# Reordered node-tick hand-off: ScalarE staging copies and TensorE tick entry in the per-tile projection and routing pipeline

A Trainium2 kernel in raw Bass, reviewed for correctness before it was run.

## The reference

~~~python
import numpy as np
import jax
import jax.numpy as jnp
def _softmax(x, axis=-1):
    return jax.nn.softmax(x, axis=axis)
def _gelu(x):
    return jax.nn.gelu(x, approximate=True)
def _silu(x):
    return jax.nn.silu(x)
def _sigmoid(x):
    return jax.nn.sigmoid(x)
def _layernorm(x, axis=-1, eps=1e-05):
    m = jnp.mean(x, axis=axis, keepdims=True)
    v = jnp.var(x, axis=axis, keepdims=True)
    return (x - m) / jnp.sqrt(v + eps)
def _scatter_add(tgt, idx, src, axis=0):
    return tgt.at[idx].add(src)
def _segment_sum(src, seg, n):
    return jax.ops.segment_sum(src, seg, n)
kernel_name = 'mk_gnn_resnorm_d1_gnn_r8_608c05'
def setup_inputs(seed: int=0):
    np.random.seed(seed)
    _w = jnp.asarray
    def _rec_inputs():
        import jax
        import jax.numpy as jnp
        _gk = jax.random.key(seed)
        x = -0.0002928 + 1 * jax.random.normal(jax.random.fold_in(_gk, 1), (6250, 256), jnp.float32)
        src = jax.random.randint(jax.random.fold_in(_gk, 2), (200000,), 0, 6250, jnp.int32)
        dst = jnp.minimum((6250 * jax.random.uniform(jax.random.fold_in(_gk, 3), (200000,)) ** 2.0).astype(jnp.int32), 49999)
        _o = jnp.argsort(dst, stable=True)
        src = src[_o]
        dst = dst[_o]
        return (x, src, dst)
    x, src, dst = _rec_inputs()
    def _L0_gnn_setup():
        import jax, jax.numpy as jnp
        import numpy as np
        N_NODES = 2048
        N_EDGES = 32768
        D_IN = 256
        D = 256
        H = 512
        E = 64
        TOP_K = 2
        CAP = 1024
        BN_EPS = 1e-05
        def _moe_ff(x, Wg, bg, w1, b1, w2, b2):
            N = x.shape[0]
            logits = x @ Wg + bg
            vals, idx = jax.lax.top_k(logits, TOP_K)
            gates = jax.nn.softmax(vals, axis=-1)
            e_flat = idx.reshape(-1)
            g_flat = gates.reshape(-1)
            tok = jnp.arange(N * TOP_K) // TOP_K
            order = jnp.argsort(e_flat)
            e_s, tok_s, g_s = (e_flat[order], tok[order], g_flat[order])
            counts = jnp.bincount(e_flat, length=E)
            offs = jnp.concatenate([jnp.zeros((1,), counts.dtype), jnp.cumsum(counts)[:-1]])
            rank = jnp.arange(N * TOP_K) - offs[e_s]
            valid = rank < CAP
            slot = jnp.where(valid, e_s * CAP + rank, E * CAP)
            buf = jnp.zeros((E * CAP + 1, D), x.dtype).at[slot].set(x[tok_s])
            h = buf[:E * CAP].reshape(E, CAP, D)
            h1 = jax.nn.gelu(jnp.einsum('ecd,edh->ech', h, w1) + b1[:, None, :], approximate=False)
            h2 = jnp.einsum('ech,ehd->ecd', h1, w2) + b2[:, None, :]
            out_buf = h2.reshape(E * CAP, D)
            y_s = jnp.where(valid[:, None], out_buf[jnp.minimum(slot, E * CAP - 1)], 0.0)
            return jnp.zeros((N, D), x.dtype).at[tok_s].add(g_s[:, None] * y_s)
        def _forward(feats, W_gc, b_gc, W_res, b_res, Wg, bg, w1, b1, w2, b2, gamma, beta, src, dst):
            n = feats.shape[0]
            ones = jnp.ones((src.shape[0],), feats.dtype)
            deg_out = jnp.clip(jax.ops.segment_sum(ones, src, num_segments=n), 1.0)
            deg_in = jnp.clip(jax.ops.segment_sum(ones, dst, num_segments=n), 1.0)
            h = feats * jax.lax.rsqrt(deg_out)[:, None]
            m = jax.ops.segment_sum(h[src], dst, num_segments=n) * jax.lax.rsqrt(deg_in)[:, None]
            gc = m @ W_gc + b_gc
            x = gc + (feats @ W_res + b_res)
            core = _moe_ff(x, Wg, bg, w1, b1, w2, b2)
            y = x + core
            mean = jnp.mean(y, axis=0)
            var = jnp.mean((y - mean) ** 2, axis=0)
            return (y - mean) * jax.lax.rsqrt(var + BN_EPS) * gamma + beta
        key = jax.random.key(seed)
        ks = jax.random.split(key, 16)
        s = lambda d: 1.0 / np.sqrt(d)
        inp = {'feats': jax.random.normal(ks[0], (N_NODES, D_IN), jnp.float32), 'W_gc': jax.random.normal(ks[1], (D_IN, D), jnp.float32) * s(D_IN), 'b_gc': jnp.zeros((D,), jnp.float32), 'W_res': jax.random.normal(ks[2], (D_IN, D), jnp.float32) * s(D_IN), 'b_res': jnp.zeros((D,), jnp.float32), 'Wg': jax.random.normal(ks[3], (D, E), jnp.float32) * s(D), 'bg': jnp.zeros((E,), jnp.float32), 'w1': jax.random.normal(ks[4], (E, D, H), jnp.float32) * s(D), 'b1': jnp.zeros((E, H), jnp.float32), 'w2': jax.random.normal(ks[5], (E, H, D), jnp.float32) * s(H), 'b2': jnp.zeros((E, D), jnp.float32), 'gamma': jnp.ones((D,), jnp.float32), 'beta': jnp.zeros((D,), jnp.float32), 'src': jax.random.randint(ks[6], (N_EDGES,), 0, N_NODES), 'dst': jax.random.randint(ks[7], (N_EDGES,), 0, N_NODES)}
        return inp
    _L0_gnn_all = _L0_gnn_setup()
    _L0_gnn_in = {k: v for k, v in _L0_gnn_all.items() if k in ('W_gc', 'b_gc', 'W_res', 'b_res', 'Wg', 'bg', 'w1', 'b1', 'w2', 'b2', 'gamma', 'beta')}
    del _L0_gnn_all
    return {'x': x, 'src': src, 'dst': dst, 'L0_gnn_W_gc': _L0_gnn_in['W_gc'], 'L0_gnn_b_gc': _L0_gnn_in['b_gc'], 'L0_gnn_W_res': _L0_gnn_in['W_res'], 'L0_gnn_b_res': _L0_gnn_in['b_res'], 'L0_gnn_Wg': _L0_gnn_in['Wg'], 'L0_gnn_bg': _L0_gnn_in['bg'], 'L0_gnn_w1': _L0_gnn_in['w1'], 'L0_gnn_b1': _L0_gnn_in['b1'], 'L0_gnn_w2': _L0_gnn_in['w2'], 'L0_gnn_b2': _L0_gnn_in['b2'], 'L0_gnn_gamma': _L0_gnn_in['gamma'], 'L0_gnn_beta': _L0_gnn_in['beta']}
def reference(x, src, dst, L0_gnn_W_gc, L0_gnn_b_gc, L0_gnn_W_res, L0_gnn_b_res, L0_gnn_Wg, L0_gnn_bg, L0_gnn_w1, L0_gnn_b1, L0_gnn_w2, L0_gnn_b2, L0_gnn_gamma, L0_gnn_beta):
    import jax
    import jax.numpy as jnp
    def _L0_gnn_ref(feats, W_gc, b_gc, W_res, b_res, Wg, bg, w1, b1, w2, b2, gamma, beta, src, dst):
        import jax, jax.numpy as jnp
        import numpy as np
        N_NODES = 2048
        N_EDGES = 32768
        D_IN = 256
        D = 256
        H = 512
        E = 64
        TOP_K = 2
        CAP = 1024
        BN_EPS = 1e-05
        def _moe_ff(x, Wg, bg, w1, b1, w2, b2):
            N = x.shape[0]
            logits = x @ Wg + bg
            vals, idx = jax.lax.top_k(logits, TOP_K)
            gates = jax.nn.softmax(vals, axis=-1)
            e_flat = idx.reshape(-1)
            g_flat = gates.reshape(-1)
            tok = jnp.arange(N * TOP_K) // TOP_K
            order = jnp.argsort(e_flat)
            e_s, tok_s, g_s = (e_flat[order], tok[order], g_flat[order])
            counts = jnp.bincount(e_flat, length=E)
            offs = jnp.concatenate([jnp.zeros((1,), counts.dtype), jnp.cumsum(counts)[:-1]])
            rank = jnp.arange(N * TOP_K) - offs[e_s]
            valid = rank < CAP
            slot = jnp.where(valid, e_s * CAP + rank, E * CAP)
            buf = jnp.zeros((E * CAP + 1, D), x.dtype).at[slot].set(x[tok_s])
            h = buf[:E * CAP].reshape(E, CAP, D)
            h1 = jax.nn.gelu(jnp.einsum('ecd,edh->ech', h, w1) + b1[:, None, :], approximate=False)
            h2 = jnp.einsum('ech,ehd->ecd', h1, w2) + b2[:, None, :]
            out_buf = h2.reshape(E * CAP, D)
            y_s = jnp.where(valid[:, None], out_buf[jnp.minimum(slot, E * CAP - 1)], 0.0)
            return jnp.zeros((N, D), x.dtype).at[tok_s].add(g_s[:, None] * y_s)
        def _forward(feats, W_gc, b_gc, W_res, b_res, Wg, bg, w1, b1, w2, b2, gamma, beta, src, dst):
            n = feats.shape[0]
            ones = jnp.ones((src.shape[0],), feats.dtype)
            deg_out = jnp.clip(jax.ops.segment_sum(ones, src, num_segments=n), 1.0)
            deg_in = jnp.clip(jax.ops.segment_sum(ones, dst, num_segments=n), 1.0)
            h = feats * jax.lax.rsqrt(deg_out)[:, None]
            m = jax.ops.segment_sum(h[src], dst, num_segments=n) * jax.lax.rsqrt(deg_in)[:, None]
            gc = m @ W_gc + b_gc
            x = gc + (feats @ W_res + b_res)
            core = _moe_ff(x, Wg, bg, w1, b1, w2, b2)
            y = x + core
            mean = jnp.mean(y, axis=0)
            var = jnp.mean((y - mean) ** 2, axis=0)
            return (y - mean) * jax.lax.rsqrt(var + BN_EPS) * gamma + beta
        return _forward(feats, W_gc, b_gc, W_res, b_res, Wg, bg, w1, b1, w2, b2, gamma, beta, src, dst)
    x = _layernorm(x + _L0_gnn_ref(x, L0_gnn_W_gc, L0_gnn_b_gc, L0_gnn_W_res, L0_gnn_b_res, L0_gnn_Wg, L0_gnn_bg, L0_gnn_w1, L0_gnn_b1, L0_gnn_w2, L0_gnn_b2, L0_gnn_gamma, L0_gnn_beta, src, dst), axis=-1)
    return x
_drawn_inputs = setup_inputs
def setup_inputs(seed=0):
    import zlib
    import numpy as np
    out = dict(_drawn_inputs(seed))
    spreads = {'L0_gnn_b_gc': (0.0, 0.1),
     'L0_gnn_b_res': (0.0, 0.1),
     'L0_gnn_bg': (0.0, 0.1),
     'L0_gnn_b1': (0.0, 0.1),
     'L0_gnn_b2': (0.0, 0.1),
     'L0_gnn_gamma': (1.0, 0.2),
     'L0_gnn_beta': (0.0, 0.1)}
    factors = {}
    for name, (base, spread) in spreads.items():
        noise = np.random.default_rng([zlib.crc32(name.encode()), seed]).standard_normal(out[name].shape)
        drawn = base * np.exp(spread * noise) if base else spread * noise
        out[name] = jnp.asarray(drawn.astype(out[name].dtype))
    for name, factor in factors.items():
        out[name] = (out[name] * factor).astype(out[name].dtype)
    return out
~~~

## The kernel before

This version passed the check below.

Parts that the change does not touch are left out, as marked.

~~~python
import concourse.bass as bass
from concourse import mybir
from contextlib import ExitStack
F32 = mybir.dt.float32
BF16 = mybir.dt.bfloat16
I32 = mybir.dt.int32
U32 = mybir.dt.uint32
I16 = mybir.dt.int16
ALU = mybir.AluOpType
ACT = mybir.ActivationFunctionType
AX = mybir.AxisListType
P = 128
N, D, EDGES = 6250, 256, 200000
H, EX, TOPK, CAP = 512, 64, 2, 1024
BN_EPS = LN_EPS = 1e-5
NT = -(-N // P)
LAST = N - (NT - 1) * P
NPAD = NT * P
EB = -(-EDGES // (P * P))
EFULL = EDGES // P
ETAIL = EDGES - EFULL * P
CPG = 8
COLS = EB * P
GCOLS = COLS // CPG
RING = 6
HOTS = 2
GROUPS = -(-EDGES // (P * CPG))
STEPS = -(-GROUPS // RING)
LASTQ = GROUPS - (STEPS - 1) * RING
LASTJ = -(-EDGES // P) - (GROUPS - 1) * CPG
HB = 32
HQ = 2
SLOTCH = CAP // P
SC = EX * SLOTCH
MAIN = 3
TG = 7
NB = NT // TG
PAD_SRC = NPAD - 1
PAD_DST = 50 * P
UNUSED = 1.0e6
DVE_NORMS = 4
DK, HK = D // P, H // P
LO = P
HI = NPAD // LO
HBATCH = -(-(-(-EDGES // P)) // HB)
def graph_moe_kernel(nc, x, src, dst, W_gc, b_gc, W_res, b_res, Wg, bg, w1, b1, w2, b2, gamma, beta, out):
    ctx = ExitStack()
    with ctx:
        def sb(name, shape, dt=F32):
            return ctx.enter_context(nc.sbuf_tensor(name, shape, dt))
        def sem(name):
            return ctx.enter_context(nc.semaphore(name))
        table = nc.dram_tensor("table", (NPAD, D), F32, kind="Internal").ap()
        nodes = nc.dram_tensor("nodes", (NPAD, D), F32, kind="Internal").ap()
        y2 = nc.dram_tensor("y2", (TOPK * NPAD, D), F32, kind="Internal").ap()
        xs = sb("xs", [P, NT, D])
        acc = sb("acc", [P, NT, D + 1])
        ident = sb("ident", [P, P])
        ones = sb("ones", [P, P])
# ... lines 60 to 70 left out
        valid = sb("valid", [P, NT])
        acc_flat = acc[:, :, :].rearrange("p t d -> p (t d)")
        raw_src = acc_flat[:, 0:COLS].bitcast(I32).rearrange("p (b e) -> p b e", e=P)
        raw_dst = acc_flat[:, COLS:2 * COLS].bitcast(I32).rearrange("p (b e) -> p b e", e=P)
# ... lines 75 to 98 left out
        tmp = sb("tmp", [P, NT])
        mS = sb("mS", [P, D])
        xS = sb("xS", [P, D])
        tS = sb("tS", [P, 4, P])
        yS = sb("yS", [P, D])
# ... lines 104 to 147 left out
        AHEAD = len(xg)
# ... lines 149 to 155 left out
        h1x = late[:, 2 * D:2 * D + H].rearrange("p (j r) -> p j r", j=HK)
        outx = mS
        mean, var, vroot, scale = xS, yS, tS[:, 0:DK, :].rearrange("p c r -> p (c r)"), tS[:, DK:2 * DK, :].rearrange("p c r -> p (c r)")
        xtra_idx = sb("xtra_idx", [P, 2], I32)
        stats = srcT[:, 0:TG * 6].rearrange("p (t s) -> p t s", s=6)
        mv = srcT[:, TG * 6:TG * 6 + 2 * NT].rearrange("p (t s) -> p t s", s=2)
        banks = [ctx.enter_context(nc.psum_tensor(f"bank{i}", [P, 512], F32)) for i in range(8)]
# ... lines 163 to 167 left out
        GB = TG * D
        s0 = 3 * GB
        SFX = 656
# ... lines 171 to 175 left out
        SCALED = len(scaled)
# ... lines 177 to 194 left out
        nd_recip, nd_root = sem("nd_recip"), sem("nd_root")
        nd_deg, nd_sqrt, nd_in, nd_tr, nd_t = sem("nd_deg"), sem("nd_sqrt"), sem("nd_in"), sem("nd_tr"), sem("nd_t")
        nd_proj, nd_y, nd_yst, nd_ytr, nd_yt, nd_logit = (sem("nd_proj"), sem("nd_y"), sem("nd_yst"), sem("nd_ytr"),
                                                          sem("nd_yt"), sem("nd_logit"))
# ... lines 199 to 234 left out
        T_BANKS = (4, 5, 6, 7)
        NTR = -(-EB // 4)
        LISTS = 3
# ... lines 238 to 244 left out
        DEPTH = 3
# ... lines 246 to 281 left out
        def _(sp):
            sp.wait_ge(ini, 1)
            for raw, edges, loaded in ((raw_src, src, src_loaded), (raw_dst, dst, dst_loaded)):
# ... lines 285 to 288 left out
                sp.dma_start(raw[r:r + 1, nb, 0:ETAIL], edges[EFULL * P:EDGES].rearrange("(r e) -> r e", r=1)).then_inc(loaded, 16)
            sp.dma_start(xs[:, 0:NT - 1, :], x[0:(NT - 1) * P, :].rearrange("(t p) d -> p t d", p=P)).then_inc(x_loaded, 16)
            sp.dma_start(xs[0:LAST, NT - 1, :], x[(NT - 1) * P:N, :]).then_inc(x_loaded, 16)
            sp.dma_start(wgc[:, :, :], W_gc.rearrange("(k p) n -> p k n", p=P)).then_inc(w_loaded, 16)
            sp.dma_start(wres[:, :, :], W_res.rearrange("(k p) n -> p k n", p=P)).then_inc(w_loaded, 16)
# ... lines 294 to 305 left out
            def weights(e, par, first):
                if not first:
                    sp.wait_ge(w1_free, e - 1)
                sp.dma_start(w1s[:, par, :, :], w1[bass.ds(e, 1), :, :].rearrange("o (k p) h -> p (o k) h", p=P)).then_inc(w1_in[par], 16)
                if not first:
                    for k in range(MAIN):
                        sp.wait_ge(l2_done[k], e - 1)
# ... lines 313 to 337 left out
            for g in range(NB):
# ... lines 339 to 342 left out
                r = g * TG * P
                sp.dma_start(out[r:r + full * P, :].rearrange("(t p) d -> p t d", p=P), acc[:, g * TG:g * TG + full, 0:D]).then_inc(stored, 16)
            sp.dma_start(out[(NT - 1) * P:N, :], acc[0:LAST, NT - 1, 0:D]).then_inc(stored, 16)
            sp.wait_ge(stored, 16 * (NB + 1))
        @block.gpsimd
        def _(pool):
# ... lines 349 to 370 left out
            def gather(it, first, final=False):
                for q in range(LASTQ if final else RING):
# ... lines 373 to 375 left out
                    pool.wait_ge(idx_ready, it * RING + (q + 1))
                    if not first:
                        pool.wait_ge(acc_added, it * RING + (q - RING + 1))
                    start()
# ... lines 380 to 405 left out
            def store_slots(e, par):
                for k in range(MAIN):
                    col = e * SLOTCH + k
                    pool.wait_ge(out_ready, e * MAIN + (k + 2))
                    start()
                    pool.indirect_dma_start(
                        out=y2[:, :], out_offset=bass.IndirectOffsetOnAxis(ap=sidx[:, col:col + 1], axis=0),
                        in_=outs[:, par, k, :], in_offset=None,
                        bounds_check=last_row, oob_is_err=False).then_inc(scattered[par][k], 16)
            nextra = pool.alloc_register("pool_nextra")
            pool.reg_mov(nextra, 0)
            def extra_chunks(e, nch):
                with pool.If(nch > MAIN):
                    with pool.Fori(MAIN, nch) as k:
                        col = nc.s_assert_within(k + e * SLOTCH, 0, SC - 1,
                                                 skip_runtime_bounds_check_because="no expert has more than SLOTCH chunks")
                        pool.reg_add(nextra, nextra, 1)
                        n = pool.snap(nextra, min_val=1, max_val=EX * SLOTCH)
                        pool.tensor_copy(xtra_idx[:, 0:1], gidx[:, bass.ds(col, 1)])
                        pool.tensor_copy(xtra_idx[:, 1:2], sidx[:, bass.ds(col, 1)]).then_inc(xtra_copied, 1)
                        pool.wait_ge(xtra_copied, n)
                        start()
                        pool.indirect_dma_start(
                            out=xgx[:, :], out_offset=None, in_=nodes[:, :],
                            in_offset=bass.IndirectOffsetOnAxis(ap=xtra_idx[:, 0:1], axis=0),
                            bounds_check=last_node, oob_is_err=False).then_inc(xtra_gathered, 16)
                        pool.wait_ge(xtra_out, n)
                        start()
                        pool.indirect_dma_start(
                            out=y2[:, :], out_offset=bass.IndirectOffsetOnAxis(ap=xtra_idx[:, 1:2], axis=0),
                            in_=outx[:, :], in_offset=None,
                            bounds_check=last_row, oob_is_err=False).then_inc(xtra_scattered, 16)
                        pool.wait_ge(xtra_scattered, n * 16)
                        start()
            def chunks_of(e):
                return pool.value_load(nch_i[0:1, e:e + 1], min_val=1, max_val=SLOTCH)
            for e in range(AHEAD):
                load_slots(e)
            pool.wait_ge(tables_done, 1)
            for e in range(EX):
                extra_chunks(e, chunks_of(e))
                if e + AHEAD < EX:
                    load_slots(e + AHEAD)
                store_slots(e, e % 2)
            pool.sem_inc(xtra_all, 1)
        @block.scalar
        def _(act):
            act.wait_ge(const_p, 2)
            act.activation(iota_n, iota_b[:, :].unsqueeze(2).to_broadcast([P, LO, HB]), ACT.Copy).then_inc(numbers_ready, 1)
            n = 0
            for which in range(LISTS):
                target = (loT, hiT, dstT)[which]
                for c in range(NTR):
                    w = min(4, EB - 4 * c) * P
                    act.wait_ge(tr_done, n + 1)
                    act.activation(target[:, c * 512:c * 512 + w], banks[T_BANKS[n % 4]][:, 0:w], ACT.Copy).then_inc(tr_copied, 1)
                    n += 1
            act.wait_ge(srch_f, 2)
            act.wait_ge(dst_f, 1)
            for t in range(0, NT, TG):
                act.activation(acc[:, t:t + TG, :], zeros[:, 0:D + 1].unsqueeze(1).to_broadcast([P, TG, D + 1]),
                               ACT.Copy).then_inc(acc_zero, 1)
            act.wait_ge(deg_ready, 1)
            act.activation(tmp[:, :], deg[:, :], ACT.Sqrt).then_inc(deg_sqrt, 1)
            act.sem_inc(nd_stored, 16)
            act.sem_inc(nd_yst, 1)
            act.wait_ge(x_loaded, 32)
            act.wait_ge(rs_ready, 1)
            for g in range(1, NB, 2):
                for t in range(TG):
                    tile = g * TG + t
                    last = act.activation(scaled[g][:, t, :], xs[:, tile, :], ACT.Identity, scale=rs[:, tile:tile + 1])
                last.then_inc(ha_ready, 1)
            act.wait_ge(mm_red, 1)
            act.dma_start(rng[0:1, 0, :], rng_f[:, 0, :]).then_inc(mm_row, 16)
            act.dma_start(rng[0:1, 1, :], rng_f[:, 1, :]).then_inc(mm_row, 16)
            act.wait_ge(b1_t, 1)
            act.activation(b1T[:, :, :], banks[3][:, 0:HK * EX], ACT.Copy)
            act.drain()
            def indices(it, q, first):
                if not first:
                    act.wait_ge(gath[q], it * (16 * CPG))
                act.activation(ring_idx[:, q, :], srcT[:, bass.ds((it * RING + q) * CPG, CPG)], ACT.Copy).then_inc(idx_ready, 1)
            def tick(i, behind):
                if i is not None:
                    act.wait_ge(nd_deg, i + 1)
                    act.activation(mS[:, :], acc[:, bass.ds(i, 1), 0:D], ACT.Copy)
                    act.activation(xS[:, :], xs[:, bass.ds(i, 1), :], ACT.Copy).then_inc(nd_in, 1)
                    act.activation(tmp[:, bass.ds(i, 1)], deg[:, bass.ds(i, 1)], ACT.Sqrt).then_inc(nd_sqrt, 1)
                def transposed_y(t):
                    act.wait_ge(nd_ytr, t + 1)
                    act.activation(ytS[:, :, :], banks[5][:, 0:D], ACT.Copy).then_inc(nd_yt, 1)
                behind(1, transposed_y)
                if i is not None:
                    act.wait_ge(nd_tr, i + 1)
                    act.activation(tS[:, :, :], banks[3][:, :], ACT.Copy).then_inc(nd_t, 1)
                def keep_y(t):
                    act.wait_ge(nd_y, t + 1)
                    act.dma_start(nodes[bass.ds(t * P, P), :], yS[:, :]).then_inc(nd_stored, 16)
                    act.activation(acc[:, bass.ds(t, 1), 0:D], yS[:, :], ACT.Copy).then_inc(nd_yst, 1)
                behind(1, keep_y)
                if i is not None:
                    r, d, s = rs[:, bass.ds(i, 1)], deg[:, bass.ds(i, 1)], tmp[:, bass.ds(i, 1)]
                    act.wait_ge(nd_recip, i + 1)
                    act.activation(s, r, ACT.Square)
                    act.drain()
                    act.activation(s, s, ACT.Identity, scale=d)
                    act.drain()
                    act.activation(s, s, ACT.Copy, scale=-0.5, bias=1.5)
                    act.drain()
                    act.activation(r, s, ACT.Identity, scale=r).then_inc(nd_root, 1)
            LEAD = RING
            for q in range(LEAD):
                indices(0, q, True)
            act.wait_ge(code_ready, 1)
            def step(it, first):
                for q in range(RING):
                    ahead = q + LEAD
                    indices(it + ahead // RING, ahead % RING, first and ahead < RING)
                    ticks_of_group(act, group_code(act, it * RING + q), tick)
            step(0, True)
            with act.Fori(1, STEPS - 1) as it:
                step(it, False)
            it = STEPS - 1
            for q in range(LASTQ):
                ticks_of_group(act, group_code(act, it * RING + q), tick)
            last_ticks(act, tick)
            act.wait_ge(gap_ready, 1)
            act.activation(gate[:, :, 1], gate[:, :, 1], ACT.Exp).then_inc(exp_ready, 1)
            nextra = act.alloc_register("act_nextra")
            act.reg_mov(nextra, 0)
            def expert(e, first):
                act.drain()
                act.activation(b1e[:, :], b1T[:, :, bass.ds(e, 1)], ACT.Copy)
                act.drain()
                nch = act.value_load(nch_i[0:1, bass.ds(e, 1)], min_val=1, max_val=SLOTCH)
                def hidden(k):
                    for j in range(HK):
                        last = act.activation(h1[:, k, j, :], banks[2 + k][:, j * P:(j + 1) * P], ACT.Gelu,
                                              bias=b1e[:, j:j + 1])
                    last.then_inc(h1_ready[k], 1)
                for k in range(MAIN):
                    act.wait_ge(l1_done[k], e + 1)
                    if not first:
                        act.wait_ge(l2_done[k], e)
                    if k == 0:
                        hidden(k)
                    else:
                        act.sem_inc(act_starts, 1)
                        with act.If(nch > k):
                            hidden(k)
                        with act.Else():
                            act.sem_inc(h1_ready[k], 1)
                with act.If(nch > MAIN):
                    with act.Fori(MAIN, nch) as k:
                        act.reg_add(nextra, nextra, 1)
                        n = act.snap(nextra, min_val=1, max_val=EX * SLOTCH)
                        act.wait_ge(xtra_l1, n)
                        for j in range(HK):
                            last = act.activation(h1x[:, j, :], banks[5][:, j * P:(j + 1) * P], ACT.Gelu,
                                                  bias=b1e[:, j:j + 1])
                        last.then_inc(xtra_h, 1)
            expert(0, True)
            with act.Fori(1, EX) as e:
                expert(e, False)
            for g in range(NB):
                act.wait_ge(centered, g + 1)
                if g >= 2:
                    act.wait_ge(sq_used, g - 1)
                act.activation(sq[:, g % 2, :, :], acc[:, g * TG:(g + 1) * TG, 0:D], ACT.Square).then_inc(squared, 1)
            act.wait_ge(var_ready, 1)
            act.activation(vroot[:, :], var[:, :], ACT.Sqrt).then_inc(var_sqrt, 1)
            def normalise(g):
                act.wait_ge(roots_ready, g + 1)
                for t in range(TG if g < NB - 1 else TG - DVE_NORMS):
                    tile = g * TG + t
                    last = act.activation(acc[:, tile, 0:D], acc[:, tile, 0:D], ACT.Identity, bias=deg[:, tile:tile + 1],
                                          scale=rs[:, tile:tile + 1])
                last.then_inc(normed, 1)
# ... lines 585 to 591 left out
        def _(dve):
            dve.memset(raw_src[:, EB - 1, :], PAD_SRC)
            dve.memset(raw_dst[:, EB - 1, :], PAD_DST)
            dve.memset(xs[:, NT - 1, :], 0.0)
            dve.memset(zeros[:, :], 0.0)
            dve.drain().then_inc(ini, 1)
# ... lines 598 to 628 left out
            def hist(i, first, n=HQ):
                for q in range(n):
                    if not first:
                        dve.wait_ge(hist_mm, i * HQ + (q - HQ + 1))
                    cols = bass.ds((i * HQ + q) * HB, HB)
# ... lines 634 to 649 left out
            def scale_nodes(g):
                if g >= SCALED:
                    dve.wait_ge(table_first, 16)
                for t in range(TG):
                    tile = g * TG + t
                    last = dve.tensor_scalar(scaled[g % SCALED][:, t, :], xs[:, tile, :], rs[:, tile:tile + 1], None, ALU.mult)
                last.then_inc(h_ready, 1)
            dve.wait_ge(x_loaded, 32)
# ... lines 658 to 703 left out
            def one_hots(it, q, first=False):
                g = it * RING + q
                if not (first and q < HOTS):
                    dve.wait_ge(group_mm, it * RING + (q - HOTS + 1))
                dve.tensor_scalar(dstq[:, q % HOTS, :], dstT[:, bass.ds(g * CPG, CPG)], neg_base[:, bass.ds(g, 1)], None, ALU.add)
# ... lines 709 to 711 left out
            def extras(g, c):
                first_tile, last_tile = field(dve, c, 0), field(dve, c, 1)
                with dve.If(last_tile > first_tile):
                    with dve.Fori(first_tile + 1, last_tile + 1) as tile:
# ... lines 716 to 724 left out
                        dve.wait_ge(groupx_mm, n)
                        dve.tensor_tensor(acc[:, bass.ds(t, 1), :], acc[:, bass.ds(t, 1), :],
                                          banks[2][:, 0:D + 1], ALU.add)
                return first_tile
            def tick(i, behind):
                if i is not None:
                    dve.drain()
                    dve.tensor_scalar(deg[:, bass.ds(i, 1)], acc[:, bass.ds(i, 1), D:D + 1], 1.0, None, ALU.max).then_inc(nd_deg, 1)
                def project(t):
                    r = rs[:, bass.ds(t, 1)]
# ... lines 735 to 788 left out
                behind(1, choose)
                if i is not None:
                    dve.wait_ge(nd_sqrt, i + 1)
                    dve.reciprocal(rs[:, bass.ds(i, 1)], tmp[:, bass.ds(i, 1)]).then_inc(nd_recip, 1)
# ... lines 793 to 795 left out
            def step(it, first, final=False):
                for q in range(LASTQ if final else RING):
                    g = it * RING + q
                    if q + 1 < (LASTQ if final else RING):
                        one_hots(it, q + 1, first)
                    elif not final:
                        one_hots(it + 1, 0)
                    c = group_code(dve, g)
                    first_tile = extras(g, c)
                    dve.drain()
                    dve.wait_ge(group_mm, g + 1)
                    dve.tensor_tensor(acc[:, bass.ds(first_tile, 1), :], acc[:, bass.ds(first_tile, 1), :],
                                      banks[q % 2][:, 0:D + 1], ALU.add).then_inc(acc_added, 1)
                    ticks_of_group(dve, c, tick)
# ... lines 810 to 869 left out
            def expert(e, par, first, final=False):
                nch = dve.value_load(nch_i[0:1, bass.ds(e, 1)], min_val=1, max_val=SLOTCH)
                extra_chunks(e, par, nch)
                if not final:
                    to_sbuf(e + 1)
                dve.wait_ge(b2_in[par], landed(e, par))
                for k in range(MAIN):
                    dve.wait_ge(l2_done[k], e + 1)
                    if not first:
                        dve.wait_ge(scattered[par][k], prior_scatter(e, par))
                    dve.tensor_tensor(outs[:, par, k, :], out_bank(k), b2s[:, par, :], ALU.add).then_inc(out_ready, 1)
            def add_beta(g):
                xv = xs[:, bass.ds(g * TG, TG), :]
                dve.tensor_tensor(xv, xv, gb[:, 1, :].unsqueeze(1).to_broadcast([P, TG, D]), ALU.add)
            to_sbuf(0)
# ... lines 885 to 899 left out
            for g in range(NB):
                dve.wait_ge(y2_in[g % 2], 16 * TOPK * (g // 2 + 1))
                for k in range(TOPK):
                    for t in range(TG):
                        tile = g * TG + t
                        last = dve.scalar_tensor_tensor(acc[:, tile, 0:D], ybuf[:, g % 2, k, t, :], gate[:, tile, k:k + 1],
                                                        acc[:, tile, 0:D], ALU.mult, ALU.add)
                    if k == 0:
                        dve.drain()
                last.then_inc(combined, 1)
            dve.wait_ge(mean_mm, 1)
            dve.tensor_scalar(mean[:, :], banks[0][:, 0:D], 1.0 / N, None, ALU.mult)
            dve.drain()
            for g in range(NB):
                yv = acc[:, g * TG:(g + 1) * TG, 0:D]
                dve.tensor_tensor(yv, yv, mean[:, :].unsqueeze(1).to_broadcast([P, TG, D]), ALU.subtract).then_inc(centered, 1)
            dve.wait_ge(var_mm, 1)
            dve.tensor_scalar(var[:, :], banks[1][:, 0:D], 1.0 / N, BN_EPS, ALU.mult, ALU.add).then_inc(var_ready, 1)
            dve.wait_ge(var_sqrt, 1)
            inv_sqrt(dve, scale[:, :], vroot[:, :], var[:, :])
            dve.drain()
            dve.tensor_tensor(scale[:, :], scale[:, :], gb[:, 0, :], ALU.mult)
            dve.drain()
            def group_roots(g):
                v, root = deg[:, g * TG:(g + 1) * TG], rs[:, g * TG:(g + 1) * TG]
                dve.wait_ge(lnvar_sqrt, g + 1)
                inv_sqrt(dve, root, tmp[:, g * TG:(g + 1) * TG], v)
                dve.drain()
                dve.scalar_tensor_tensor(v, mv[:, g * TG:(g + 1) * TG, 0], -1.0, root, ALU.mult, ALU.mult).then_inc(roots_ready, 1)
            for g in range(NB):
                yv = acc[:, g * TG:(g + 1) * TG, 0:D]
                dve.tensor_tensor(yv, yv, scale[:, :].unsqueeze(1).to_broadcast([P, TG, D]), ALU.mult)
                dve.drain()
                dve.tensor_tensor(yv, yv, xs[:, g * TG:(g + 1) * TG, :], ALU.add)
                dve.drain()
                for t in range(TG):
                    dve.bn_stats(stats[:, t, :], acc[:, g * TG + t, 0:D])
                dve.drain()
                for t in range(TG):
                    dve.bn_aggr(mv[:, g * TG + t, :], stats[:, t, :])
                dve.drain()
                dve.tensor_scalar(deg[:, g * TG:(g + 1) * TG], mv[:, g * TG:(g + 1) * TG, 1], LN_EPS, None,
                                  ALU.add).then_inc(lnvar_ready, 1)
                if g:
                    group_roots(g - 1)
            group_roots(NB - 1)
            for t in range(DVE_NORMS):
                tile = NT - DVE_NORMS + t
                last = dve.tensor_scalar(acc[:, tile, 0:D], acc[:, tile, 0:D], mv[:, tile, 0:1], rs[:, tile:tile + 1],
                                         ALU.subtract, ALU.mult)
            last.then_inc(normed_d, 1)
        @block.tensor
        def _(pe):
            pe.wait_ge(const_d, 1)
            n = 0
            for which in range(LISTS):
                if which < 2:
                    pe.wait_ge(srch_f, which + 1)
                    lists = stage[:, (2 + which) * COLS:(3 + which) * COLS]
                else:
                    pe.wait_ge(dst_f, 1)
                    lists = srcT[:, :]
                for c in range(NTR):
                    if n >= 4:
                        pe.wait_ge(tr_copied, n - 3)
                    for j in range(min(4, EB - 4 * c)):
                        b = 4 * c + j
                        last = pe.transpose(banks[T_BANKS[n % 4]][:, j * P:(j + 1) * P], lists[:, b * P:(b + 1) * P], ident[:, :])
                    last.then_inc(tr_done, 1)
                    n += 1
            pe.wait_ge(dst_f, 2)
            for a in range(2):
                last = pe.transpose(banks[1][0:EB, a * P:(a + 1) * P], mnmx[:, a, :], ident[:, :])
            last.then_inc(mm_tr, 1)
            def hist(i, first, n=HQ, final=False):
                for q in range(n):
                    pe.wait_ge(hots_ready, i * HQ + (q + 1))
                    for c in range(HB):
                        last = pe.matmul(banks[0][:, 0:HI], lo_hot[:, q, :, c], hi_hot[:, q, :, c],
                                         start=first and q == 0 and c == 0, stop=final and q == n - 1 and c == HB - 1,
                                         skip_group_check=True)
                    last.then_inc(hist_mm, 1)
            hist(0, True)
            with pe.Fori(1, HBATCH // HQ) as i:
                hist(i, False)
            hist(HBATCH // HQ, False, HBATCH % HQ, True)
            pe.wait_ge(mm_row, 32)
            pe.matmul(banks[1][:, 0:GCOLS], ones[0:1, :], rng[0:1, 0, :], start=True, stop=True).then_inc(nb_done, 1)
            pe.wait_ge(code_ready, 1)
            extra = pe.alloc_register("pe_extra")
            pe.reg_mov(extra, 0)
            def multiply(bank, hots, q, done, n):
                for j in range(n):
                    last = pe.matmul(bank[:, 0:D + 1], hots[:, j, :], ring(q)[:, j, :], start=j == 0, stop=j == n - 1)
                last.then_inc(done, 1)
            def tick(i, behind):
                if i is not None:
                    pe.wait_ge(nd_deg, i + 1)
                def places(t):
                    pe.wait_ge(nd_pick, t + (DEPTH + 1))
                    pe.matmul(banks[2][:, 5 * EX:6 * EX], tri[:, :], picked[:, :], start=True, stop=False)
                    pe.matmul(banks[2][:, 5 * EX:6 * EX], ones_b[:, :], taken[:, :], start=False, stop=True).then_inc(nd_rank, 1)
                behind(2, places)
                def slots(t):
                    pe.wait_ge(nd_sel, t + (DEPTH + 1))
                    closing = isinstance(t, int) and t == NT - 1
                    for k in range(TOPK):
                        for a in range(2):
                            last = pe.matmul(banks[6 + a][:, :], lo1[:, k, a, :], sel[:, k, :], start=False,
                                             stop=closing and k == TOPK - 1, skip_group_check=True)
                    last.then_inc(nd_slot, 1)
                behind(3, slots)
                if i is not None:
                    pe.wait_ge(nd_in, i + 1)
                    for k in range(2 * DK):
                        last = pe.transpose(banks[3][:, k * P:(k + 1) * P], (mS if k < DK else xS)[:, (k % DK) * P:(k % DK + 1) * P],
                                            ident[:, :])
                    last.then_inc(nd_tr, 1)
                def transpose_y(t):
                    pe.wait_ge(nd_y, t + 1)
                    for k in range(DK):
                        last = pe.transpose(banks[5][:, k * P:(k + 1) * P], yS[:, k * P:(k + 1) * P], ident[:, :])
                    last.then_inc(nd_ytr, 1)
                behind(1, transpose_y)
                if i is not None:
                    pe.wait_ge(nd_t, i + 1)
                    for a in range(2):
                        for k in range(DK):
                            last = pe.matmul(banks[4][:, a * D:(a + 1) * D], tS[:, a * DK + k, :], (wgc, wres)[a][:, k, :],
                                             start=k == 0, stop=k == DK - 1)
                    last.then_inc(nd_proj, 1)
                def logits(t):
                    pe.wait_ge(nd_yt, t + 1)
                    for k in range(DK):
                        last = pe.matmul(banks[5][:, D:D + EX], ytS[:, k, :], wg[:, k, :], start=k == 0, stop=k == DK - 1)
                    last.then_inc(nd_logit, 1)
                behind(1, logits)
            pe.sem_inc(nd_rank, DEPTH)
            pe.sem_inc(nd_slot, DEPTH + 1)
            pe.sem_inc(out_ready, 1)
            pe.wait_ge(w_loaded, 16 * 7)
            for j in range(HK):
                last = pe.transpose(banks[3][:, j * EX:(j + 1) * EX], b1r[:, j * P:(j + 1) * P], ident[0:EX, 0:EX])
            last.then_inc(b1_t, 1)
            zb = zeros[:, :].bitcast(BF16)
            pe.wait_ge(tr_copied, LISTS * NTR)
            for a in range(2):
                pe.matmul(banks[6 + a][:, :], zb[:, 0:P], zb[:, 0:SC], start=True, stop=False, skip_group_check=True)
            def step(it, first, final=False):
                for q in range(LASTQ if final else RING):
                    g = it * RING + q
                    c = group_code(pe, g)
                    first_tile, last_tile = field(pe, c, 0), field(pe, c, 1)
                    n = LASTJ if final and q == LASTQ - 1 else CPG
                    pe.wait_ge(gath[q], it * (16 * CPG) + 16 * n)
                    if first and q == RING // 2:
                        pe.wait_ge(high_ones, 1)
                    pe.wait_ge(hot_ready, g + 1)
                    if not (first and q < 2):
                        pe.wait_ge(acc_added, g - 1)
                    multiply(banks[q % 2], hot[q % HOTS], q, group_mm, n)
                    with pe.If(last_tile > first_tile):
                        with pe.Fori(first_tile + 1, last_tile + 1) as t:
                            pe.reg_add(extra, extra, 1)
                            seen = pe.snap(extra, min_val=1, max_val=GROUPS * NT)
                            pe.wait_ge(hotx_ready, seen)
                            multiply(banks[2], hotx, q, groupx_mm, n)
                    ticks_of_group(pe, c, tick)
            step(0, True)
            with pe.Fori(1, STEPS - 1) as it:
                step(it, False)
            step(STEPS - 1, False, True)
            last_ticks(pe, tick)
            pe.matmul(banks[5][:, 2 * P:2 * P + EX], ones_b[:, :], taken[:, :], start=True, stop=True).then_inc(slots_mm, 1)
            nextra = pe.alloc_register("pe_nextra")
            pe.reg_mov(nextra, 0)
            ROUND = 2 * AHEAD
            def transpose_tokens(i, j, lead=False):
                b = j % AHEAD
                for k in range(MAIN):
                    pe.wait_ge(gathered[b][k], i * (16 * 2) + (j // AHEAD * 16 + 16))
                    for c in range(DK):
                        last = pe.transpose(banks[k // 2][:, (k % 2) * D + c * P:(k % 2) * D + (c + 1) * P],
                                            xg[b][:, k, c * P:(c + 1) * P], ident[:, :])
                        if k == 0 and c == 0 and not lead:
                            last.then_inc(w1_free, 1)
                last.then_inc(tokens_t, 1)
# ... lines 1087 to 1096 left out
            def expert(i, j, final=False):
# ... lines 1098 to 1109 left out
                with pe.If(nch > MAIN):
                    with pe.Fori(MAIN, nch) as k:
# ... lines 1112 to 1124 left out
                        pe.transpose(banks[5][:, 0:P], ident[:, :], ident[:, :])
                if not final:
                    transpose_tokens(i, j + 1)
                pe.wait_ge(w2_in[par], landed(e, par))
# ... lines 1129 to 1148 left out
            for g in range(NB):
                pe.wait_ge(combined, g + 1)
                for t in range(TG):
                    tile = g * TG + t
                    last = pe.matmul(banks[0][:, 0:D], (ones_last if tile == NT - 1 else ones)[:, :], acc[:, tile, 0:D],
                                     start=tile == 0, stop=tile == NT - 1)
            last.then_inc(mean_mm, 1)
# ... lines 1156 to 1163 left out
_INS = ['x', 'src', 'dst', 'L0_gnn_W_gc', 'L0_gnn_b_gc', 'L0_gnn_W_res', 'L0_gnn_b_res', 'L0_gnn_Wg', 'L0_gnn_bg',
        'L0_gnn_w1', 'L0_gnn_b1', 'L0_gnn_w2', 'L0_gnn_b2', 'L0_gnn_gamma', 'L0_gnn_beta']
_OUTS = [((6250, 256), 'float32')]
def kernel(**inputs):
# ... lines 1168 to 1173 left out
    for name in _INS:
        a = _np.ascontiguousarray(inputs[name])
        arrays[f"in_{name}_dram"] = a
        args.append(nc.dram_tensor(f"in_{name}_dram", a.shape, _mybir.dt.from_np(a.dtype), kind="ExternalInput").ap())
    for i, (shape, dtype) in enumerate(_OUTS):
        dt = _mybir.dt.from_np(_np.dtype(dtype))
        args.append(nc.dram_tensor(f"out_{i}_dram", shape, dt, kind="ExternalOutput").ap())
# ... lines 1181 to 1184 left out
~~~

## The change

The change shortens the path from a finished node tile to its projection. ScalarE stages the tile's features into `xS` before it waits for the degree, because those features do not depend on the aggregation, and `nd_in` is then raised by the `mS` copy alone. TensorE no longer waits for `nd_deg` at the top of a tick. It can run the routing matmuls of older tiles at once, and it meets the current tile through `nd_in`, which ScalarE raises only after `nd_deg`.

~~~diff
--- before.py
+++ after.py
@@ -487,11 +487,11 @@
                     act.wait_ge(gath[q], it * (16 * CPG))
                 act.activation(ring_idx[:, q, :], srcT[:, bass.ds((it * RING + q) * CPG, CPG)], ACT.Copy).then_inc(idx_ready, 1)
             def tick(i, behind):
                 if i is not None:
+                    act.activation(xS[:, :], xs[:, bass.ds(i, 1), :], ACT.Copy)
                     act.wait_ge(nd_deg, i + 1)
-                    act.activation(mS[:, :], acc[:, bass.ds(i, 1), 0:D], ACT.Copy)
-                    act.activation(xS[:, :], xs[:, bass.ds(i, 1), :], ACT.Copy).then_inc(nd_in, 1)
+                    act.activation(mS[:, :], acc[:, bass.ds(i, 1), 0:D], ACT.Copy).then_inc(nd_in, 1)
                     act.activation(tmp[:, bass.ds(i, 1)], deg[:, bass.ds(i, 1)], ACT.Sqrt).then_inc(nd_sqrt, 1)
                 def transposed_y(t):
                     act.wait_ge(nd_ytr, t + 1)
                     act.activation(ytS[:, :, :], banks[5][:, 0:D], ACT.Copy).then_inc(nd_yt, 1)
@@ -992,10 +992,8 @@
                 for j in range(n):
                     last = pe.matmul(bank[:, 0:D + 1], hots[:, j, :], ring(q)[:, j, :], start=j == 0, stop=j == n - 1)
                 last.then_inc(done, 1)
             def tick(i, behind):
-                if i is not None:
-                    pe.wait_ge(nd_deg, i + 1)
                 def places(t):
                     pe.wait_ge(nd_pick, t + (DEPTH + 1))
                     pe.matmul(banks[2][:, 5 * EX:6 * EX], tri[:, :], picked[:, :], start=True, stop=False)
                     pe.matmul(banks[2][:, 5 * EX:6 * EX], ones_b[:, :], taken[:, :], start=False, stop=True).then_inc(nd_rank, 1)
~~~

## The check

The check is the build for the chip, then a run in the instruction-level simulator with its race detector on. The run must end, and the outputs must be finite and agree with the reference within bounds. The ways it can end:

A. it passes
B. a data race: two accesses to the same memory (SBUF, PSUM or DRAM) that nothing orders, a PSUM bank conflict among them
C. a semaphore race: a wait that different increments can meet, or an increment or clear that is not ordered with a wait and can change what the wait sees
D. deadlock or hang: instructions wait on each other for ever, whether the build finds the cycle, the simulator stops, or the run times out
E. NaN or inf turns up in an output or on the way
F. wrong values: finite, but they differ from the reference by more than the check allows
G. a read of memory that was never written or still holds another tile's data, or an access out of bounds
H. the build refuses the kernel: no space, an operand or instruction that the hardware rules do not allow, or a check of the builder such as low-precision accumulation
I. the chip stops the program with an error

## The review, before the run

**ScalarE, `xS`.** The copy now precedes `act.wait_ge(nd_deg, i + 1)`.
- The earlier reader is TensorE's transposes of tick i-1. ScalarE passed `act.wait_ge(nd_tr, i + 1)` for that tile in its previous tick, so the overwrite is ordered.
- The source `xs` is covered by `act.wait_ge(x_loaded, 32)`. The visible later write, `add_beta`, belongs to the expert phase.

Safe.

**`nd_in`.** There is still one increment per tick, now on the second of two in-order ScalarE copies. The old code relied on the same order with the copies swapped. TensorE's `pe.wait_ge(nd_in, i + 1)` still covers `mS` and `xS`. Counts are unchanged.

**`nd_deg`.** ScalarE still waits for it, and removing a waiter changes no count. No new wait is added, and no increment is removed or moved behind another wait, so no new cycle can form.

**What TensorE's removed wait ordered.** From the `nd_in` wait onward, `nd_deg` is implied through ScalarE. That covers banks 3, 4 and 5. Two stages run earlier in the tick: `places` and `slots`.

**`slots`, banks 6 and 7.** It waits for `nd_sel` of tile i-3 and accumulates into banks that no other visible code touches in this phase. Safe.

**`places`, bank 2.** This is the place that deserves the least trust. It writes `banks[2][:, 5*EX:6*EX]`, columns 320 to 383. Bank 2 is also the accumulator for groups that cross a tile boundary. TensorE runs `multiply(banks[2], hotx, q, groupx_mm, n)`, and VectorE's `extras` waits for `groupx_mm` and reads `banks[2][:, 0:D + 1]`, columns 0 to 256. The columns are disjoint but the 2 KiB bank and all four quadrants are shared. The Trainium skill's PSUM page says a TensorE write and a VectorE read of one bank and quadrant collide even at different columns.

Trace a group whose edges cross from tile i to tile i+1:
- TensorE waits for `hotx_ready`, multiplies into bank 2, raises `groupx_mm`, then enters `ticks_of_group`.
- VectorE wakes on `groupx_mm` and reads 257 columns of bank 2. It then waits for `group_mm`, adds the main bank, and enters its tick. Only there does it raise `nd_deg`.
- The old TensorE tick stopped at `nd_deg >= i+1`, so the bank 2 read was finished.
- The new tick goes straight to `pe.wait_ge(nd_pick, t + (DEPTH + 1))` with t = i-2.

VectorE's picking code is not shown. The pipeline implies that `choose` (`behind(1, choose)`) raises `nd_pick` for tile i-2 during VectorE's tick i-1. That tick normally belongs to an earlier group, so the wait is already met.

Other waits do not help:
- `hotx_ready` is raised before VectorE reads bank 2.
- `acc_added >= g - 1` covers only groups through g-2.
- `group_mm` and `groupx_mm` run from TensorE to VectorE, the wrong direction.

So nothing orders the `places` matmul after the `extras` read.

**Does it occur?** A tile normally finishes in exactly the groups that have extras. Near the end a tile has about 2048 edges against 1024 per group, and 49 tiles finish over 196 groups. `places` starts at i = 2. Tile 2 ends near edge 200000·sqrt(384/6250) ≈ 49600, around group 48. From there nearly every finishing tile has the overlap. The VectorE read takes hundreds of nanoseconds, while TensorE has only some branches before its matmul.

**Rank read of bank 2 by VectorE.** The next `places` waits for the next `nd_pick`, which should follow the rank read in VectorE's program order. Probably safe.

**Values.** `start=True` clears written-bits and leaves data, and the columns are disjoint. If the bank conflict went unreported, the numbers would probably agree. That is the main route to a pass, along with `nd_pick` being raised later in the hidden code than inferred.

**Build, bounds, uninitialised reads.** No shape, allocation or operand changed.

Chances: A 17%, B 74%, C 2%, D 2%, E 1%, F 2%, G 1%, H 0%, I 1%.

Forecast: B

## The result

The version failed with a data race.

~~~text
PsumBankConflict: PSUM bank conflict (core 0): DVE READ(bank2) and the earlier PE WRITE(bank2) both use PSUM bank 2, partitions 0-31, and nothing orders them: the earlier instruction is PE instruction #2054 and engine DVE is only synchronized with PE instructions through #2052. Two engines may not access one 2048-byte PSUM bank within the same 32-partition quadrant at the same time, reads included and whether or not their bytes overlap (here partitions 0-127 on PE and 0-127 on DVE): the bank is one single-ported RAM per partition and the hardware does not arbitrate. On trn2 the NEFF runs to completion and NRT reports TRAINIUM_NC_ERROR_TYPE_PSUM_COLLISION (NRT_EXEC_COMPLETED_WITH_ERR, code 1004), a colliding read can return corrupted data and a colliding Activation or DVE write is mostly dropped; measured for every pairing of a PE write, an Activation read or write and a DVE read or write in one block, clean across quadrants and across banks. Order the two with a semaphore wait, or put them on different banks. (neuron-cc's scheduler fences such pairs, in a pass concourse does not run; Tile serializes the accesses to each PSUM bank.)
Prior Instruction I-11945 :  PE Matmult out=[dt.float32@bank2_set+320:[[512, 128], [1, 64]]] in=[dt.bfloat16@taken_set:[[64, 128], [1, 64]], dt.bfloat16@ones_b_set:[[128, 128], [1, 128]]] start_tensor_calc=False stop_tensor_calc=True tile_size=(128, 128) tile_position=(0, 0)  update:S[nd_rank]++1
Current Instruction I-7864 : DVE TensorTensor out=[dt.float32@acc_set:R[DVE_tmp_7869][[12593, 128], [1, 257]]] in=[dt.float32@acc_set:R[DVE_tmp_7869][[12593, 128], [1, 257]], dt.float32@bank2_set:[[512, 128], [1, 257]]] op=AluOpType.add 
~~~

## The repair

A later version passed the same check. Against the failing version:

~~~diff
--- before.py
+++ after.py
@@ -987,38 +987,38 @@
             pe.matmul(banks[1][:, 0:GCOLS], ones[0:1, :], rng[0:1, 0, :], start=True, stop=True).then_inc(nb_done, 1)
             pe.wait_ge(code_ready, 1)
             extra = pe.alloc_register("pe_extra")
             pe.reg_mov(extra, 0)
             def multiply(bank, hots, q, done, n):
                 for j in range(n):
                     last = pe.matmul(bank[:, 0:D + 1], hots[:, j, :], ring(q)[:, j, :], start=j == 0, stop=j == n - 1)
                 last.then_inc(done, 1)
             def tick(i, behind):
-                def places(t):
-                    pe.wait_ge(nd_pick, t + (DEPTH + 1))
-                    pe.matmul(banks[2][:, 5 * EX:6 * EX], tri[:, :], picked[:, :], start=True, stop=False)
-                    pe.matmul(banks[2][:, 5 * EX:6 * EX], ones_b[:, :], taken[:, :], start=False, stop=True).then_inc(nd_rank, 1)
-                behind(2, places)
                 def slots(t):
                     pe.wait_ge(nd_sel, t + (DEPTH + 1))
                     closing = isinstance(t, int) and t == NT - 1
                     for k in range(TOPK):
                         for a in range(2):
                             last = pe.matmul(banks[6 + a][:, :], lo1[:, k, a, :], sel[:, k, :], start=False,
                                              stop=closing and k == TOPK - 1, skip_group_check=True)
                     last.then_inc(nd_slot, 1)
                 behind(3, slots)
                 if i is not None:
                     pe.wait_ge(nd_in, i + 1)
                     for k in range(2 * DK):
                         last = pe.transpose(banks[3][:, k * P:(k + 1) * P], (mS if k < DK else xS)[:, (k % DK) * P:(k % DK + 1) * P],
                                             ident[:, :])
                     last.then_inc(nd_tr, 1)
+                def places(t):
+                    pe.wait_ge(nd_pick, t + (DEPTH + 1))
+                    pe.matmul(banks[2][:, 5 * EX:6 * EX], tri[:, :], picked[:, :], start=True, stop=False)
+                    pe.matmul(banks[2][:, 5 * EX:6 * EX], ones_b[:, :], taken[:, :], start=False, stop=True).then_inc(nd_rank, 1)
+                behind(2, places)
                 def transpose_y(t):
                     pe.wait_ge(nd_y, t + 1)
                     for k in range(DK):
                         last = pe.transpose(banks[5][:, k * P:(k + 1) * P], yS[:, k * P:(k + 1) * P], ident[:, :])
                     last.then_inc(nd_ytr, 1)
                 behind(1, transpose_y)
                 if i is not None:
                     pe.wait_ge(nd_t, i + 1)
                     for a in range(2):
~~~

## Which parts matter

Each of these was run through the same check:

- only the part of the repair at lines 996 to 1000 (from `def places(t):`) of the failing version: deadlocked ("DeadlockException: Deadlock detected! / simulate(): machine quiescent with 10 timeline(s) still parked — deadlock: /   core 0 I-12049: parked on SemWait { wait: SyncWait { sync_type: semaphore, id: 134, ant_name: Some("hot_ready"), wait_mode: sem_ge_reg, wait_value: None, wait_reg: Some("PE_tmp_12046") }, receive_overhead_ns: 12 }")
- only the part of the repair at lines 1016 to 1016 (from `def transpose_y(t):`) of the failing version: failed with a data race, as before

## Why

**The fault.** Two uses share PSUM bank 2. Groups that span tiles accumulate there with `multiply(banks[2], hotx, q, groupx_mm, n)`, and VectorE's `extras` then reads `banks[2][:, 0:D + 1]`, columns 0 to 256. TensorE's `places` writes `banks[2][:, 5 * EX:6 * EX]`, columns 320 to 383. The columns are disjoint, but the bank and all 128 partitions are the same.

Before the change, TensorE's tick opened with `pe.wait_ge(nd_deg, i + 1)`. VectorE raises `nd_deg` in its own tick, after `extras` and a `dve.drain()`, so that wait also kept `places` behind the bank 2 read. The change deleted it, because ScalarE's `nd_in` already implies `nd_deg`. That holds only for code after `pe.wait_ge(nd_in, i + 1)`, and `places` stood before it.

**How the message arises.**
- TensorE finishes the extra multiply and raises `groupx_mm`.
- It enters the tick and meets only `pe.wait_ge(nd_pick, t + (DEPTH + 1))`, for a tile two ticks older.
- It issues both `places` matmuls.
- VectorE, released by `groupx_mm`, reads bank 2 with nothing ordering it after those matmuls.

The prior instruction matches the second `places` matmul: `bank2_set+320`, operands `taken_set` and `ones_b_set`, `update:S[nd_rank]++1`. The current one is the `extras` add of 257 columns. "synchronized with PE instructions through #2052" against #2054 fits the last extra multiply followed by the two `places` matmuls. That reading of the numbers is an inference. A multiply issued after `places` would have covered #2054 through its `groupx_mm`, so the read belongs to a multiply issued before it.

**The repair.** It moves `places` below `pe.wait_ge(nd_in, i + 1)` and the transposes. The chain is now:
- VectorE reads bank 2, drains and raises `nd_deg`.
- ScalarE waits for `nd_deg` and raises `nd_in`.
- TensorE waits for `nd_in`, then writes bank 2.

These are real semaphore edges, so the repair cures the fault rather than silencing the check. The top wait stays deleted, and `slots` still runs early, on banks 6 and 7. ScalarE's reordered `xS` and `mS` copies are untouched in the passing version, so they have nothing to do with the fault.

**The part runs.** The two parts are halves of one move, and both are needed.
- Inserting the late copy alone leaves the early `places` in place, and the race remains.
- Removing the early `places` alone removes it altogether. No visible line then raises `nd_rank` beyond the initial `pe.sem_inc(nd_rank, DEPTH)`. In TensorE's order, `pe.wait_ge(hot_ready, g + 1)` in `step` comes after the ticks of earlier groups, and TensorE parks there. The likely holder is VectorE, stuck in a tick on `nd_rank`: in its `step`, `one_hots` for a group comes after the ticks of groups two or more earlier. The lines that wait for `nd_rank` and raise `hot_ready` are left out, so this is inferred.

Restoring only the deleted wait, with the ScalarE reorder kept, should also cure it (not run).

**Not settled:** which group and tile the report came from (a count of TensorE transposes and matmuls points to group 48 and tile 2, but the message does not name them), and the bodies of `behind`, `ticks_of_group` and VectorE's picking code.

## On a chip

Yes, it can do harm whenever the two accesses overlap in time. The Trainium skill's PSUM page says a TensorE write and a VectorE read in one bank and quadrant raise PSUM_COLLISION (the run ends with status 1004) and that the read mostly returns wrong data, which here would be added into `acc`. This rests on that page and the tool message; no run on a chip is shown.

## The review in hindsight

The forecast B was right, and the review named the exact pair the tool reported. The deciding step was to ask what the deleted wait had ordered besides its obvious use: "From the `nd_in` wait onward, `nd_deg` is implied through ScalarE", followed by listing the stages that run earlier in the tick. It then compared banks rather than columns, and checked `hotx_ready`, `acc_added`, `group_mm` and `groupx_mm` one by one before it said that nothing orders the two.

Two small points rested on unseen code. "`places` starts at i = 2" and the onset "around group 48" depend on `behind` and `ticks_of_group`, which are left out. The message fits both: up to the last extra multiply of group 48, with ticks 0 and 1 done and one extra multiply at the end of each of tiles 0, 1 and 2, the printed code issues 2052 TensorE transposes and matmuls, if the tool counts those alone. The timing of `nd_pick` was also inferred, but the review marked that as a possible route to a pass.

## What to carry to other kernels

When a wait is deleted because a later wait implies it, list every instruction between the old wait and the later one, and check what each touches. A wait at the head of a stage may also protect a buffer that has nothing to do with its name. For PSUM, compare accesses by bank and 32-partition quadrant: disjoint columns of one bank and quadrant still need an order between engines. Moving the early work below the remaining wait can keep part of the saving without losing the order.
